# A change to a kernel

A Trainium2 kernel in raw Bass. Each change is traced through the code before it is run; then its result is given, and at the end why.

## The inputs

From the reference program:

~~~python
kernel_name = 'mk_adj_ffn_d1_adj_r2_9a0968'
~~~

The reference program's inputs, by name, type and shape:

~~~text
x: float32 [512, 128]
adj: int32 [512, 512]
L0_gnn_h_neigh: float32 [512, 128]
L0_gnn_Wq: float32 [128, 128]
L0_gnn_bq: float32 [128]
L0_gnn_Wk: float32 [128, 128]
L0_gnn_bk: float32 [128]
L0_gnn_Wv: float32 [128, 128]
L0_gnn_bv: float32 [128]
L0_gnn_Wo: float32 [128, 128]
L0_gnn_bo: float32 [128]
L0_gnn_E: float32 [2, 128]
L0_ffn_w1s: float32 [255, 128]
L0_ffn_b1s: float32 [255]
L0_ffn_w2s: float32 [255, 128, 128]
L0_ffn_b2s: float32 [255, 128]
~~~

## The kernel

This version passes the check below. Parts that the changes do not touch are left out, as marked.

~~~python
from contextlib import ExitStack
import concourse.bass as bass
from concourse import mybir
F32 = mybir.dt.float32
I32 = mybir.dt.int32
F16 = mybir.dt.float16
BF16 = mybir.dt.bfloat16
AX_X = mybir.AxisListType.X
ALU = mybir.AluOpType
ACT = mybir.ActivationFunctionType
P = 128
N_TOK = 512
N_NEIGH = 512
D = 128
HEADS = 8
DH = D // HEADS
TILES = N_TOK // P
NT = N_NEIGH // P
UNITS = TILES * HEADS
DEPTH = 7
LEVELS = DEPTH + 1
NODES = 2 ** LEVELS - 1
NODES_PAD = 2 ** LEVELS
LEAVES = 2 ** DEPTH
LEAF0 = LEAVES - 1
EPS = 1e-5
MASKED = 1e9
SCALE = float(DH) ** -0.5
RING = 4
W2_PARTS = 4
HALF = 4
STEP = 2 * HALF
DVE_BANKS = (0, 2, 3, 5, 7)
ACT_BANKS = (1, 4, 6)
DVE_SUMS = 3
POOL_SUMS = 2
SUMS = DVE_SUMS + POOL_SUMS
BIAS_BANK = 7
SUMMED_AFTER = ((), (0, 1), (2,), (3,))
STORED_AFTER = ((), (), (0, 1), (2, 3))
LAG = 2
QUAD = 4
SLOTS = 2 * QUAD
V_COLS = 32
TINY = 1e-30
LATE = (2, 6)
WARM_UP = 12
PARTS = 3
SIDE = 2
BANDS = 4
BAND = P // BANDS
PRODUCTS = ((0, 0), (0, 1), (1, 2))
SPLIT_AT = 3 * (NODES_PAD // W2_PARTS)
Q_SLICES = ((0, P), (P, N_TOK))
TILE_SLICES = tuple((lo // P, hi // P) for lo, hi in Q_SLICES)
GROUPS = ((0, 2), (2, 4))
WQ, WK, WV, WO = 0, SIDE, 2 * SIDE, 2 * SIDE + 1
BQ, BK, EDGE = 0, SIDE, 2 * SIDE
BIASES = 2 * D + NODES
BV, BO, B1 = 0, D, 2 * D
def entry_registers(engine, name):
    return [engine.alloc_register(f"{name}{i}") for i in range(STEP)]
def first_entries(engine, entry, nodes, s):
    engine.reg_load(entry[HALF:], nodes[0:1, s * NODES_PAD:s * NODES_PAD + HALF])
def entries_ahead(nc, engine, entry, nodes, at):
    at = nc.s_assert_within(at + HALF, HALF, TILES * NODES_PAD + HALF - STEP,
                            skip_runtime_bounds_check_because="at is a multiple of STEP inside the lists")
    engine.reg_load(entry, nodes[0:1, bass.ds(at, STEP)])
def node_at(engine, entry, j):
    return engine.snap(entry[(j + HALF) % STEP], min_val=0, max_val=NODES)
def list_lengths(nc, engine, entries):
    _, lengths = nc.values_load_multi_w_load_instructions(
        entries[0:1, 0:TILES], engines=(engine,), min_val=STEP, max_val=NODES_PAD)
    return lengths
def tile_turns(eng, lengths, entry, nodes, turn, after):
    start = STEP
    for s in range(TILES):
        end = eng.snap(lengths[s] + start)
        if entry is not None:
            first_entries(eng, entry, nodes, s)
        with eng.Fori(start, end, STEP) as e:
            turn(s, e, e - start + s * NODES_PAD)
        after(s, end)
        start = end
def gnn_ffn_kernel(nc, x, adj, neigh_t, w_t, cols, rows, w1_t, w2_t, b2, x1_rows, out):
    with ExitStack() as ctx:
        def sb(name, shape, dt=F32):
            return ctx.enter_context(nc.sbuf_tensor(name, shape, dt))
        def ps(name):
            return ctx.enter_context(nc.psum_tensor(name, [P, 512], F32))
        def sem(name):
            return ctx.enter_context(nc.semaphore(name))
        def view(tensor, lo, size, dt, pattern, **dims):
            return tensor.rearrange("p a n -> p (a n)").bitcast(dt)[:, lo:lo + size].rearrange(pattern, **dims)
        w2 = sb("w2", [P, NODES_PAD, D])
        x_sb = sb("x_sb", [P, TILES, D])
        mask = sb("mask", [P, TILES, N_NEIGH], BF16)
# ... lines 98 to 105 left out
        row_sb = sb("row_sb", [P, BIASES])
        w1_sb = sb("w1_sb", [P, NODES])
        b2_sb = sb("b2_sb", [P, 2, D])
        ident = sb("ident", [P, P])
        ones_h = sb("ones_h", [P, P], F16)
        before = sb("before", [P, P], F16)
# ... lines 112 to 150 left out
        entries = sb("entries", [1, TILES], I32)
# ... lines 152 to 163 left out
        slots = [spare[:, lo // D:(lo + N_NEIGH) // D, :].rearrange("p a n -> p (a n)") for lo in (0, 7168)
                 ] + [prob_t[:, i, :] for i in range(2)
                      ] + [spare[:, lo // D:(lo + N_NEIGH) // D, :].rearrange("p a n -> p (a n)")
                           for lo in (512, 1024, 1536, 2048)]
        perm = view(prob[:], 0, TILES * N_TOK, F16, "p (t s) -> p t s", s=N_TOK)
        chosen = view(prob[:], TILES * N_TOK, 2 * TILES * NODES_PAD, F16, "p (c k) -> p c k", c=2)
        nodes = row_room[0:1, :].bitcast(I32)
# ... lines 171 to 177 left out
        s_ps = ctx.enter_context(nc.psum_tensor("s_ps", [P, 4, 512], F32))
        score_ps = [s_ps[:, i, :] for i in range(RING)]
        turn_ps = [ps(f"turn_ps{i}") for i in range(2)]
# ... lines 181 to 183 left out
        back_ps = [b[:, 2 * P:4 * P].rearrange("p (h c) -> p h c", c=V_COLS) for b in (aux_ps, misc_ps)]
        product_ps = [s_ps[:, j, 0:D] for j in range(HALF)] + [
            b[:, 0:D] for b in (turn_ps[0], turn_ps[1], aux_ps, misc_ps)]
        x_in, adj_in, w_in, neigh_in = sem("x_in"), sem("adj_in"), sem("w_in"), sem("neigh_in")
        col_in, row_in, b2_zero, b2_in, w1_in = (
# ... lines 189 to 203 left out
        scored, masked, exped, turned, summed = (
            sem("scored"), sem("masked"), sem("exped"), sem("turned"), sem("summed"))
        moved = [sem(f"moved{i}") for i in range(2)]
        o_out, o_back, o_scaled, o_moved = sem("o_out"), sem("o_back"), sem("o_scaled"), sem("o_moved")
        vstep = sem("vstep")
# ... lines 209 to 213 left out
        placed, perm_ready, path_sorted, path_s_ready, h_sorted, hs_ready = (
            sem("placed"), sem("perm_ready"), sem("path_sorted"), sem("path_s_ready"), sem("h_sorted"),
            sem("hs_ready"))
        pos_ready, counts_moved, tokens_moved = sem("pos_ready"), sem("counts_moved"), sem("tokens_moved")
        tokens_sorted, counted, active_ready, ranked, chosen_ready, listed, lists_ready = (
            sem("tokens_sorted"), sem("counted"), sem("active_ready"), sem("ranked"), sem("chosen_ready"),
            sem("listed"), sem("lists_ready"))
        picked_ready, weighted, picked_split, weight_sorted, coef_ready, coef_turned, coef_t_ready = (
            sem("picked_ready"), sem("weighted"), sem("picked_split"), sem("weight_sorted"), sem("coef_ready"),
            sem("coef_turned"), sem("coef_t_ready"))
        x1_sorted, biased, bias_moved, acc_zero, zero_ready = (
            sem("x1_sorted"), sem("biased"), sem("bias_moved"), sem("acc_zero"), sem("zero_ready"))
        multiplied = [sem(f"multiplied{j}") for j in range(STEP)]
        added = [sem(f"added{i}") for i in range(len(DVE_BANKS))]
        scaled, pooled = ([sem(f"{what}{i}") for i in range(len(ACT_BANKS))] for what in ("scaled", "pooled"))
        tile_done, stored = sem("tile_done"), sem("stored")
        def emptied(j):
            return added[DVE_BANKS.index(j)] if j in DVE_BANKS else scaled[ACT_BANKS.index(j)]
        def moved_before(u):
            return (u + 1) // 2, u // 2
        block = ctx.enter_context(nc.Block())
        @block.sync
        def _(sp):
            sp.dma_start(x_sb[:], x.rearrange("(t p) d -> p t d", p=P)).then_inc(x_in, 16)
            sp.dma_start(msg[:], neigh_t).then_inc(neigh_in, 16)
            sp.dma_start(adj_sb, adj.rearrange("(t p) n -> p t n", p=P)).then_inc(adj_in, 16)
            sp.wait_ge(b2_zero, 1)
            sp.dma_start(b2_sb[:, 0, :], b2[0:P, :]).then_inc(b2_in, 16)
            sp.dma_start(b2_sb[0:NODES - P, 1, :], b2[P:NODES, :]).then_inc(b2_in, 16)
            sp.wait_ge(adj_in, 16)
            sp.wait_ge(w1_in, 16)
            per = NODES_PAD // W2_PARTS
            for i in range(W2_PARTS):
                n0, n1 = i * per, min((i + 1) * per, NODES)
                if n0 == SPLIT_AT:
                    sp.wait_ge(summed, UNITS // QUAD)
                sp.dma_start(w2[:, n0:n1, :], w2_t[:, n0 * D:n1 * D].rearrange("p (n o) -> p n o", o=D)
                             ).then_inc(w2_in[i], 16)
        @block.gpsimd
        def _(pool):
# ... lines 254 to 276 left out
            nc.gpsimd.memset(ones_h[:], 1.0).then_inc(consts2, 1)
            nc.gpsimd.memset(w2[:, NODES:NODES_PAD, :], 0.0).then_inc(consts2, 1)
            nc.gpsimd.memset(path[:], 0.0).then_inc(consts2, 1)
            nc.gpsimd.memset(before[:], 1.0).then_inc(consts2, 1)
# ... lines 281 to 284 left out
            nc.gpsimd.iota(count_row[:], [[1, N_TOK]], base=0, channel_multiplier=0,
                           allow_small_or_imprecise_dtypes=True).then_inc(consts2, 1)
            nc.gpsimd.iota(tile_row[:], [[P, TILES + 1]], base=0, channel_multiplier=0,
                           allow_small_or_imprecise_dtypes=True).then_inc(consts2, 1)
            nc.gpsimd.iota(node_col[:], [[P, 2]], base=-NODES, channel_multiplier=1,
                           allow_small_or_imprecise_dtypes=True).then_inc(consts2, 1)
            nc.gpsimd.iota(token_col[:], [[P, TILES]], base=0, channel_multiplier=1,
                           allow_small_or_imprecise_dtypes=True).then_inc(consts2, 1)
            for i, (t0, t1) in enumerate(GROUPS):
                pool.wait_ge(veps_ready, 3 + i)
# ... lines 295 to 300 left out
            for t in range(TILES):
                nc.gpsimd.indirect_dma_start(out=acc[:, 0, t, :], out_offset=None, in_=x1_rows,
                                             in_offset=bass.IndirectOffsetOnAxis(ap=token_s[:, t:t + 1], axis=0)
                                             ).then_inc(x1_sorted, 16)
            pool.wait_ge(lists_ready, 2)
            pool.wait_ge(acc_zero, SUMS - 1)
            def add_scaled(s, e, at):
                for i in range(len(ACT_BANKS)):
                    pool.wait_ge(scaled[i], e + STEP)
                    if i + POOL_SUMS < len(ACT_BANKS):
                        pool.wait_ge(pooled[i + POOL_SUMS], e)
                    if i >= POOL_SUMS:
                        pool.wait_ge(pooled[i - POOL_SUMS], e + STEP)
                    mine = acc[:, DVE_SUMS + i % POOL_SUMS, s, :]
                    nc.gpsimd.tensor_tensor(mine, mine, scaled_sb[:, i, :], ALU.add).then_inc(pooled[i], STEP)
            def store(s, end):
                for tile in STORED_AFTER[s]:
                    pool.wait_ge(tile_done, tile + 1)
                    nc.gpsimd.indirect_dma_start(out=out, out_offset=bass.IndirectOffsetOnAxis(
                        ap=token_s[:, tile:tile + 1], axis=0), in_=result[:, tile, :], in_offset=None
                                                 ).then_inc(stored, 16)
            tile_turns(nc.gpsimd, list_lengths(nc, pool.engine, entries), None, nodes, add_scaled, store)
            pool.wait_ge(stored, 16 * TILES)
        @block.scalar
        def _(act):
# ... lines 326 to 330 left out
            def keys(g):
                act.wait_ge(k_done, g + 1)
                nc.scalar.activation(k_0[:, g, :], score_ps[g], ACT.Identity, bias=col_sb[:, BK + g:BK + g + 1]
                                     ).then_inc(k_moved[g], 1)
                nc.scalar.activation(k_f[:, g, :], score_ps[g], ACT.Identity, bias=col_sb[:, BK + g:BK + g + 1]
                                     ).then_inc(k_moved[g], 1)
            def key_second(g):
                act.wait_ge(k_first[g], 2)
                nc.scalar.activation(k_1[:, g, :], k_r[:, g, :], ACT.Copy).then_inc(k_second[g], 1)
            def query(i, g, bank):
                lo, hi = Q_SLICES[i]
                act.wait_ge(q_done[i], (SIDE, g + 1)[i])
                nc.scalar.activation(q_f[:, g, lo:hi], bank, ACT.Identity, bias=bq_scaled[:, g:g + 1], scale=-SCALE
                                     ).then_inc(q_moved[i], 1)
            def query_first(i):
                lo, hi = Q_SLICES[i]
                act.wait_ge(q_moved[i], SIDE)
                nc.scalar.activation(q_st[:, 0, :, lo:hi], q_f[:, :, lo:hi], ACT.Copy).then_inc(q_first[i], 1)
            act.wait_ge(col_in, 16)
            keys(0)
            act.wait_ge(bq_ready, 1)
            for g in range(SIDE):
                query(0, g, turn_ps[1][:, g * P:(g + 1) * P])
            query_first(0)
            key_second(0)
            keys(1)
            def values_out(t):
                act.wait_ge(summed, 2 * (t + 1))
                nc.scalar.activation(o_t[:, (t % 2) * 2 * P:(t % 2 + 1) * 2 * P], o_ps[t % 2], ACT.Copy
                                     ).then_inc(o_out, 1)
            for u in range(UNITS + LAG):
                v = u - LAG
                if v >= 0 and v % 2 == 0:
                    act.wait_ge(turned, v + 1)
                    if v >= SLOTS:
                        act.wait_ge(summed, (v - SLOTS) // QUAD + 1)
                    nc.scalar.activation(slots[v % SLOTS], turn_ps[0][:], ACT.Copy).then_inc(moved[0], 1)
                if u < UNITS:
                    t, h = divmod(u, HEADS)
                    act.wait_ge(masked, u + 1)
                    nc.scalar.activation(prob[:, u % RING, :], prob[:, u % RING, :], ACT.Exp,
                                         bias=negmax[:, t, h:h + 1], scale=-1.0).then_inc(exped, 1)
                if u == 1:
                    key_second(1)
                if u == 2:
                    query(1, 0, misc_ps[:, P:])
                if u == 3:
                    query(1, 1, misc_ps[:, P:])
                    query_first(1)
                if u >= 13 and (u - 13) % HEADS == 0:
                    values_out((u - 13) // HEADS)
            values_out(TILES - 1)
            for i, (t0, t1) in enumerate(GROUPS):
                act.wait_ge(o_turned, i + 1)
                nc.scalar.activation(o_t[:, t0 * P:t1 * P], turn_ps[i][:, t0 * P:t1 * P], ACT.Copy
                                     ).then_inc(ot_ready, 1)
            act.wait_ge(x1_ready, len(GROUPS))
            act.dma_start(x1_rows.rearrange("(t p) d -> p t d", p=P), x1[:]).then_inc(x1_out, 16)
            for i, (t0, t1) in enumerate(GROUPS):
                act.wait_ge(h_turned, 3 + i)
                nc.scalar.activation(h_t[:, t0 * P:t1 * P], turn_ps[i][:, t0 * P:t1 * P], ACT.Copy
                                     ).then_inc(ht_ready, 1)
            act.preload_act_table(ACT.Gelu)
            act.wait_ge(zero_ready, 1)
            act.wait_ge(summed, UNITS // QUAD)
            for j in range(1, SUMS):
                nc.scalar.activation(acc[:, j], zero_col[:].unsqueeze(2).to_broadcast([P, TILES, D]), ACT.Copy
                                     ).then_inc(acc_zero, 1)
            act.wait_ge(picked_ready, 1)
            nc.scalar.activation(picked[:], picked[:], ACT.Abs).then_inc(weighted, 1)
            act.wait_ge(weighted, 1)
            nc.scalar.activation(picked[:], picked[:], ACT.Gelu).then_inc(weighted, 1)
            act.wait_ge(path_sorted, 1)
            nc.scalar.activation(path_s[:], s_ps[:, 2:4, :].rearrange("p b (s n) -> p (b s) n", n=NODES_PAD),
                                 ACT.Copy).then_inc(path_s_ready, 1)
            act.wait_ge(listed, 1)
            nc.scalar.activation(nodes[:, 0:TILES * NODES_PAD], s_ps[0:1, 0:2, :].rearrange("p a n -> p (a n)"), ACT.Copy,
                                 bias=float(NODES)).then_inc(lists_ready, 1)
            act.wait_ge(h_sorted, 1)
            nc.scalar.activation(hs_t[:], turn_ps[1][:], ACT.Copy).then_inc(hs_ready, 1)
            act.wait_ge(lists_ready, 2)
            lengths = list_lengths(nc, act.engine, entries)
            for c in range(2):
                act.wait_ge(coef_turned, c + 1)
                nc.scalar.activation(coef_t[:, c, :], (turn_ps[1], misc_ps)[c][:], ACT.Copy
                                     ).then_inc(coef_t_ready, 1)
            for i in range(len(ACT_BANKS)):
                act.sem_inc(scaled[i], STEP)
            entry = entry_registers(nc.scalar, "entry_act")
            def scale(s, e, at):
                for i, j in enumerate(ACT_BANKS):
                    if i and ACT_BANKS[i - 1] < HALF <= j:
                        entries_ahead(nc, nc.scalar, entry, nodes, at)
                    act.wait_ge(multiplied[j], e)
                    act.wait_ge(pooled[i], e)
                    nc.scalar.activation(scaled_sb[:, i, :], product_ps[j], ACT.Copy,
                                         scale=coef[:, s, bass.ds(node_at(nc.scalar, entry, j), 1)]
                                         ).then_inc(scaled[i], STEP)
            def move_biases(s, end):
                if s < len(GROUPS):
                    t0, t1 = GROUPS[s]
                    act.wait_ge(biased, s + 1)
                    nc.scalar.activation(acc[:, SUMS, t0:t1], misc_ps[:, t0 * D:t1 * D].rearrange(
                        "p (t d) -> p t d", d=D), ACT.Copy).then_inc(bias_moved, 1)
            tile_turns(nc.scalar, lengths, entry, nodes, scale, move_biases)
        @block.tensor
        def _(pe):
            def keep_busy(n):
                for _ in range(n):
                    nc.tensor.matmul(s_ps[:, 3, :], ones_h[:], count_row[:], start=True, stop=True)
            def transposes(bank, src, done, t0=0, t1=TILES):
                for t in range(t0, t1):
                    last = nc.tensor.transpose(bank[:, t * P:(t + 1) * P], src[:, t, :], ident[:])
                last.then_inc(done, 1)
            def queries(i, g, bank):
                lo, hi = Q_SLICES[i]
                nc.tensor.matmul(bank, w_sb[:, WQ + g, :], h_t[:, lo:hi], start=True, stop=True
                                 ).then_inc(q_done[i], 1)
            pe.wait_ge(idle_ready, 1)
            for _ in range(WARM_UP):
                nc.tensor.matmul(score_ps[3], idle[:, 0:P], idle, start=True, stop=True)
            pe.wait_ge(consts, 3)
            pe.wait_ge(w_in, 16)
            pe.wait_ge(msg_ready, 1)
            nc.tensor.matmul(score_ps[0], w_sb[:, WK, :], msg[:], start=True, stop=True).then_inc(k_done, 1)
            pe.wait_ge(h_ready, 1)
            transposes(turn_ps[0], h_sb, h_turned, *TILE_SLICES[0])
            nc.tensor.matmul(score_ps[1], w_sb[:, WK + 1, :], msg[:], start=True, stop=True).then_inc(k_done, 1)
            pe.wait_ge(ht_ready, 1)
            for g in range(SIDE):
                queries(0, g, turn_ps[1][:, g * P:(g + 1) * P])
            for m in range(NT):
                last = nc.tensor.matmul(score_ps[2][:, m * D:(m + 1) * D], msg[:, m * P:(m + 1) * P],
                                        w_sb[:, WV, :], start=True, stop=True)
            last.then_inc(v_done, 1)
            pe.wait_ge(h_ready, 2)
# ... lines 467 to 480 left out
                        pe.wait_ge(q_first[u // HEADS], 1)
                        pe.wait_ge(q_second[u // HEADS], 1)
                        pe.wait_ge(q_third[u // HEADS], 1)
                    if u == 2:
                        pe.wait_ge(v_ready, 1)
                for i, (k, q) in enumerate(PRODUCTS):
                    for u in units:
                        t, h = divmod(u, HEADS)
                        g, band = divmod(h, BANDS)
                        rows = slice(band * BAND, (band + 1) * BAND)
                        ins = nc.tensor.matmul(score_ps[u % RING], q_st[rows, q, g, t * P:(t + 1) * P],
                                               k_st[rows, k, g, :], start=(i == 0), stop=(i == len(PRODUCTS) - 1))
                        if i == len(PRODUCTS) - 1:
                            ins.then_inc(scored, 1)
            def weighted_values(quad, m):
                t, g = divmod(quad, 2)
                if m == 0:
                    for i in range(2):
                        pe.wait_ge(moved[i], 2 * (quad + 1))
                    if quad == 0:
                        pe.wait_ge(v_ready, 1)
                    if quad == 2:
                        pe.wait_ge(q_moved[1], SIDE)
                    if g == 0 and t >= 2:
                        pe.wait_ge(o_moved, t - 1)
                for j in range(QUAD):
                    h = g * QUAD + j
                    last = nc.tensor.matmul(o_ps[t % 2][j * V_COLS:(j + 1) * V_COLS, g * P:(g + 1) * P],
                                            v_st[:, m, h, :], slots[(quad * QUAD + j) % SLOTS][:, m * P:(m + 1) * P],
                                            start=(m == 0), stop=(m == NT - 1))
                if m == NT - 1:
                    last.then_inc(summed, 1)
            def values_back(t):
                pe.wait_ge(o_out, t + 1)
                for g in range(2):
                    lo = ((t % 2) * 2 + g) * P
                    last = nc.tensor.transpose((aux_ps, misc_ps)[t % 2][:, (2 + g) * P:(3 + g) * P],
                                               o_t[:, lo:lo + P], ident[:])
                last.then_inc(o_back, 1)
            scores(0)
            scores(1)
            for u in range(UNITS):
                if u >= 2 and u % 2 == 0 and u + 2 < UNITS and u not in LATE:
                    scores(u // 2 + 1)
                if u >= QUAD + 1:
                    weighted_values(*divmod(u - QUAD - 1, NT))
                if u >= 14 and (u - 14) % HEADS == 0:
                    values_back((u - 14) // HEADS)
                pe.wait_ge(exped, u + 1)
                if u >= 2:
                    pe.wait_ge(moved[u % 2], moved_before(u)[u % 2])
                if u == 1:
                    pe.wait_ge(q_moved[0], SIDE)
                for m in range(NT):
                    last = nc.tensor.transpose(turn_ps[u % 2][:, m * P:(m + 1) * P],
                                               prob[:, u % RING, m * P:(m + 1) * P], ident[:])
                last.then_inc(turned, 1)
                if u in (1, 2):
                    if u == 1:
                        pe.wait_ge(ht_ready, 2)
                    else:
                        pe.wait_ge(q_moved[1], 1)
                    queries(1, u - 1, misc_ps[:, P:])
                if u in LATE:
                    scores(u // 2 + 1)
            for step in range(UNITS - QUAD - 1, UNITS):
                weighted_values(*divmod(step, NT))
            pe.wait_ge(o_moved, GROUPS[0][1])
            transposes(turn_ps[0], o_sb, o_turned, *GROUPS[0])
            values_back(TILES - 1)
            pe.wait_ge(consts2, 10)
            keep_busy(2)
            pe.wait_ge(o_moved, TILES)
            transposes(turn_ps[1], o_sb, o_turned, *GROUPS[1])
            keep_busy(1)
            for i, (t0, t1) in enumerate(GROUPS):
                pe.wait_ge(ot_ready, i + 1)
                for t in range(t0, t1):
                    last = nc.tensor.matmul((misc_ps, aux_ps)[i][:, t * D:(t + 1) * D], o_t[:, t * P:(t + 1) * P],
                                            w_sb[:, WO, :], start=True, stop=True)
                last.then_inc(projected, 1)
            for i, (t0, t1) in enumerate(GROUPS):
                keep_busy((11, 3)[i])
                pe.wait_ge(h_ready, 3 + i)
                transposes(turn_ps[i], h_sb, h_turned, t0, t1)
            pe.wait_ge(w1_in, 16)
            for i, (t0, t1) in enumerate(GROUPS):
                pe.wait_ge(ht_ready, 3 + i)
                for t in range(t0, t1):
                    last = nc.tensor.matmul(s_ps[:, i, (t - t0) * NODES_PAD:(t - t0) * NODES_PAD + NODES],
                                            h_t[:, t * P:(t + 1) * P], w1_sb[:], start=True, stop=True)
                last.then_inc(node_scored, 1)
            keep_busy(13)
            pe.wait_ge(path_ready, 1)
            for t in range(TILES):
                last = nc.tensor.matmul(aux_ps[:, 0:1], path[:, t, LEAF0:NODES], ones_h[:, 0:1],
                                        start=(t == 0), stop=(t == TILES - 1))
            last.then_inc(leaves_counted, 1)
            keep_busy(1)
            pe.wait_ge(leaf_count_ready, 1)
            for t in range(TILES):
                dst = turn_ps[0][:, t * LEAVES:(t + 1) * LEAVES]
                nc.tensor.matmul(dst, leaf_count[:], before[:], start=True, stop=False)
                for other in range(t):
                    nc.tensor.matmul(dst, ones_h[:], path[:, other, LEAF0:NODES], start=False, stop=False)
                last = nc.tensor.matmul(dst, before[:], path[:, t, LEAF0:NODES], start=False, stop=True)
            last.then_inc(placed, 1)
            def by_order(dst, s, values, stop=True):
                n = len(values(0))
                for t in range(TILES):
                    for i, value in enumerate(values(t)):
                        last = nc.tensor.matmul(dst, perm[:, t, s * P:(s + 1) * P], value,
                                                start=(t == 0 and i == 0), stop=(t == TILES - 1 and i == n - 1))
                return last
# ... lines 595 to 602 left out
            pe.wait_ge(active_ready, 1)
            nc.tensor.matmul(misc_ps[:, 0:TILES], before[:], active_h[:, 0, :], start=True, stop=True)
            nc.tensor.matmul(misc_ps[:, TILES:2 * TILES], ones_h[:], active_h[:, 0, :], start=True, stop=False)
            nc.tensor.matmul(misc_ps[:, TILES:2 * TILES], before[:], active_h[:, 1, :], start=False, stop=True)
            for c in range(2):
                last = nc.tensor.matmul(misc_ps[0:1, 2 * TILES:3 * TILES], ones_h[:, 0:1], active_h[:, c, :],
# ... lines 609 to 612 left out
            for s in range(TILES):
                last = by_order(turn_ps[0][:, s:s + 1], s, lambda t: [token_col[:, t:t + 1]])
            last.then_inc(tokens_sorted, 1)
            for s in range(TILES):
                last = by_order(s_ps[:, 2 + s // 2, (s % 2) * NODES_PAD:(s % 2 + 1) * NODES_PAD], s,
                                lambda t: [path[:, t, :]])
            last.then_inc(path_sorted, 1)
# ... lines 620 to 630 left out
                                lambda t: [picked_p[:, t].rearrange("p i l -> p (i l)")])
            last.then_inc(weight_sorted, 1)
            pe.wait_ge(h_split, 2)
            for t in range(TILES):
                for i in range(2):
                    last = nc.tensor.matmul(turn_ps[1][:], h_p[:, t, i, :], perm[:, t, :],
                                            start=(t == 0 and i == 0), stop=(t == TILES - 1 and i == 1))
            last.then_inc(h_sorted, 1)
            for i in range(W2_PARTS):
                pe.wait_ge(w2_in[i], 16)
            pe.wait_ge(b2_in, 32)
            pe.wait_ge(lists_ready, 2)
            lengths = list_lengths(nc, pe.engine, entries)
            pe.wait_ge(tokens_moved, 1)
            pe.wait_ge(hs_ready, 1)
            pe.wait_ge(coef_ready, 1)
            for c in range(2):
                transposes((turn_ps[1], misc_ps)[c], coef[:, :, c * P:(c + 1) * P], coef_turned)
            entry = entry_registers(nc.tensor, "entry_pe")
            def products(s, e, at):
                for j in range(STEP):
                    if j == HALF:
                        entries_ahead(nc, nc.tensor, entry, nodes, at)
                    pe.wait_ge(emptied(j), e)
                    if s == 0 and j == HALF:
                        pe.wait_ge(coef_t_ready, 2)
                    if j == BIAS_BANK and 1 <= s <= len(GROUPS):
                        pe.wait_ge(bias_moved, s)
                    nc.tensor.matmul(product_ps[j], hs_t[:, s * P:(s + 1) * P],
                                     w2[:, bass.ds(node_at(nc.tensor, entry, j), 1), :
                                        ].rearrange("p n o -> p (n o)"), start=True, stop=True
                                     ).then_inc(multiplied[j], STEP)
            def biases(s, end):
                if s < len(GROUPS):
                    pe.wait_ge(emptied(BIAS_BANK), end)
                    for tile in range(*GROUPS[s]):
                        for c in range(2):
                            last = nc.tensor.matmul(misc_ps[:, tile * D:(tile + 1) * D],
                                                    coef_t[:, c, tile * P:(tile + 1) * P], b2_sb[:, c, :],
                                                    start=(c == 0), stop=(c == 1))
                    last.then_inc(biased, 1)
            tile_turns(nc.tensor, lengths, entry, nodes, products, biases)
        @block.vector
        def _(dve):
            steps = [0]
            def then(ins):
                steps[0] += 1
                ins.then_inc(vstep, 1)
                dve.wait_ge(vstep, steps[0])
            def statistics(src, t0=0, t1=TILES):
                for t in range(t0, t1):
                    ins = nc.vector.bn_stats(stats[:, t, :], src[:, t, :])
                then(ins)
                for t in range(t0, t1):
                    ins = nc.vector.bn_aggr(mv[:, t, :], stats[:, t, :])
                then(ins)
                nc.vector.tensor_scalar(veps[:, t0:t1], mv[:, t0:t1, 1], EPS, None, ALU.add).then_inc(veps_ready, 1)
            def normalise(src, nth, t0=0, t1=TILES):
                dve.wait_ge(rstd_ready, nth)
                for t in range(t0, t1):
                    ins = nc.vector.tensor_scalar(h_sb[:, t, :], src[:, t, :], mv[:, t, 0:1],
                                                  rstd[:, t:t + 1], ALU.subtract, ALU.mult)
                ins.then_inc(h_ready, 1)
            def split(src, parts, done, at=0):
                for i in range(len(parts)):
                    nc.vector.tensor_copy(parts[i], src).then_inc(done, 1)
                    at += 1
                    if i < len(parts) - 1:
                        dve.wait_ge(done, at)
                        nc.vector.tensor_tensor(src, src, parts[i], ALU.subtract).then_inc(done, 1)
                        at += 1
                        dve.wait_ge(done, at)
            def mixed(out, part, side, whole):
                return nc.vector.scalar_tensor_tensor(out=out, in0=part, scalar=side[:, 0:1], in1=whole,
                                                      op0=ALU.mult, op1=ALU.add)
            nc.vector.memset(idle, 0.0).then_inc(idle_ready, 1)
            dve.wait_ge(lane_ready, 1)
            then(nc.vector.tensor_scalar(odd[:], lane[:], BAND // 2, None, ALU.bitwise_and))
            nc.vector.tensor_scalar(from_odd[:], odd[:], 0.0, -1.0, ALU.is_gt, ALU.mult).then_inc(sides_ready, 1)
            nc.vector.tensor_scalar(from_even[:], odd[:], 0.0, -1.0, ALU.is_equal, ALU.mult).then_inc(sides_ready, 1)
            for i in range(len(DVE_BANKS)):
                dve.sem_inc(added[i], STEP)
            dve.wait_ge(col_in, 16)
            nc.vector.tensor_scalar(bq_scaled[:], col_sb[:, BQ:BQ + SIDE], -SCALE, None, ALU.mult).then_inc(bq_ready, 1)
            dve.wait_ge(x_in, 16)
            for t0, t1 in TILE_SLICES:
                statistics(x_sb, t0, t1)
            dve.wait_ge(neigh_in, 16)
            nc.vector.tensor_scalar(msg[:], msg[:], col_sb[:, EDGE:EDGE + 1], None, ALU.add).then_inc(msg_ready, 1)
            def turn_back(i, bank):
                lo, hi = Q_SLICES[i]
                dve.wait_ge(h_turned, i + 1)
                nc.vector.tensor_copy(h_t[:, lo:hi], bank).then_inc(ht_ready, 1)
            def keys_first(g):
                dve.wait_ge(k_moved[g], 2)
                mixed(k_st[:, 0, g, :], k_0[:, g, :], from_odd, k_f[:, g, :]).then_inc(k_first[g], 1)
                mixed(k_r[:, g, :], k_0[:, g, :], from_even, k_f[:, g, :]).then_inc(k_first[g], 1)
            def keys_third(g):
                dve.wait_ge(k_second[g], 1)
                dve.wait_ge(k_first[g], 2)
                mixed(k_st[:, 1, g, :], k_1[:, g, :], from_even, k_r[:, g, :]).then_inc(k_third[g], 1)
            def query_mixed(i):
                lo, hi = Q_SLICES[i]
                dve.wait_ge(q_first[i], 1)
                mixed(q_r[:, :, lo:hi], q_st[:, 0, :, lo:hi], from_odd, q_f[:, :, lo:hi]).then_inc(q_mixed[i], 1)
            def query_third(i):
                lo, hi = Q_SLICES[i]
                dve.wait_ge(q_second[i], 1)
                dve.wait_ge(q_mixed[i], 1)
                mixed(q_st[:, 2, :, lo:hi], q_st[:, 1, :, lo:hi], from_odd, q_r[:, :, lo:hi]).then_inc(q_third[i], 1)
            def masks(i):
                t0, t1 = TILE_SLICES[i]
                nc.vector.tensor_scalar(mask[:, t0:t1], adj_sb[:, t0:t1], 0.0, MASKED, ALU.is_equal, ALU.mult
                                        ).then_inc(mask_ready, 1)
# ... lines 745 to 763 left out
            def normalise_values(t):
                dve.wait_ge(o_back, t + 1)
                nc.vector.tensor_scalar(psums[:, t, :], back_ps[t % 2][:, :, DH], TINY, None, ALU.max
                                        ).then_inc(o_scaled, 1)
                dve.wait_ge(o_scaled, 2 * t + 1)
                nc.vector.reciprocal(psums[:, t, :], psums[:, t, :]).then_inc(o_scaled, 1)
                dve.wait_ge(o_scaled, 2 * t + 2)
                nc.vector.tensor_tensor(o_sb[:, t, :].rearrange("p (h c) -> p h c", c=DH), back_ps[t % 2][:, :, 0:DH],
                                        psums[:, t, :].unsqueeze(2).to_broadcast([P, HEADS, DH]), ALU.mult
                                        ).then_inc(o_moved, 1)
            for u in range(UNITS + LAG):
# ... lines 775 to 780 left out
                if u == 3:
                    keys_third(1)
                if u == 4:
                    masks(1)
                if u == 5:
                    query_mixed(1)
                if u == 7:
                    query_third(1)
                if u < UNITS:
                    t, h = divmod(u, HEADS)
                    dve.wait_ge(scored, u + 1)
                    if u >= RING:
                        dve.wait_ge(turned, u - RING + 1)
                    nc.vector.tensor_tensor_reduce(out=prob[:, u % RING, :], in0=score_ps[u % RING],
                                                   in1=mask[:, t, :], scale=1.0, scalar=0.5 * MASKED,
                                                   op0=ALU.add, op1=ALU.min,
                                                   accum_out=negmax[:, t, h:h + 1]).then_inc(masked, 1)
                v = u - LAG
                if v >= 0 and v % 2 == 1:
                    dve.wait_ge(turned, v + 1)
                    if v >= SLOTS:
                        dve.wait_ge(summed, (v - SLOTS) // QUAD + 1)
                    nc.vector.tensor_copy(slots[v % SLOTS], turn_ps[1][:]).then_inc(moved[1], 1)
                if u >= 15 and (u - 15) % HEADS == 0:
                    normalise_values((u - 15) // HEADS)
            normalise_values(TILES - 1)
            dve.wait_ge(x_biased, 1)
            for i, (t0, t1) in enumerate(GROUPS):
                dve.wait_ge(projected, i + 1)
                nc.vector.tensor_tensor(x1[:, t0:t1], x_sb[:, t0:t1], (misc_ps, aux_ps)[i][:, t0 * D:t1 * D
                                        ].rearrange("p (t d) -> p t d", d=D), ALU.add).then_inc(x1_ready, 1)
                dve.wait_ge(x1_ready, i + 1)
                statistics(x1, t0, t1)
            for i, (t0, t1) in enumerate(GROUPS):
                normalise(x1, 3 + i, t0, t1)
            dve.wait_ge(h_ready, 4)
            nc.vector.tensor_copy(h_p[:, :, 0, :], h_sb[:]).then_inc(h_split, 1)
            dve.wait_ge(h_split, 1)
            nc.vector.tensor_tensor(h_p[:, :, 1, :], h_sb[:], h_p[:, :, 0, :], ALU.subtract).then_inc(h_split, 1)
            node_scores = s_ps[:, 0:2, :].rearrange("p b (t n) -> p (b t) n", n=NODES_PAD)
            b1 = row_sb[:, B1:].unsqueeze(1)
            dve.wait_ge(consts2, 10)
            for i, (t0, t1) in enumerate(GROUPS):
                dve.wait_ge(node_scored, i + 1)
                then(nc.vector.tensor_tensor(scores_b[:, t0:t1, 0:LEAF0], node_scores[:, t0:t1, 0:LEAF0],
                                             b1[:, :, 0:LEAF0].to_broadcast([P, t1 - t0, LEAF0]), ALU.add))
                nc.vector.tensor_scalar(sides[:, t0:t1, 0:LEAF0, 0], scores_b[:, t0:t1, 0:LEAF0], 0.0, None,
                                        ALU.is_le)
                ins = nc.vector.tensor_scalar(sides[:, t0:t1, 0:LEAF0, 1], scores_b[:, t0:t1, 0:LEAF0], 0.0, None,
                                              ALU.is_gt)
            then(ins)
            for l in range(DEPTH):
                n, at = 2 ** l, 2 ** l - 1
                child = path[:, :, 2 * at + 1:2 * at + 1 + 2 * n].rearrange("p t (n c) -> p t n c", c=2)
                ins = nc.vector.tensor_tensor(child, sides[:, :, at:at + n, :], path[:, :, at:at + n].unsqueeze(3
                                              ).to_broadcast([P, TILES, n, 2]), ALU.mult)
                if l < DEPTH - 1:
# ... lines 838 to 840 left out
            nc.vector.tensor_copy(leaf_count[:], aux_ps[:, 0:1].to_broadcast([P, P])).then_inc(leaf_count_ready, 1)
            then(nc.vector.tensor_tensor(scores_b[:, :, LEAF0:NODES], node_scores[:, :, LEAF0:NODES],
                                         b1[:, :, LEAF0:NODES].to_broadcast([P, TILES, LEAVES]), ALU.add))
            dve.wait_ge(path_ready, 1)
            then(nc.vector.tensor_tensor(prod[:, :, 0:NODES], scores_b[:, :, 0:NODES], path[:, :, 0:NODES],
                                         ALU.mult))
            dve.wait_ge(placed, 1)
            then(nc.vector.tensor_tensor(place_l, turn_ps[0][:].rearrange("p (t n) -> p t n", n=LEAVES),
                                         path[:, :, LEAF0:NODES], ALU.mult))
            then(nc.vector.tensor_reduce(pos[:], place_l, AX_X, ALU.add))
            nc.vector.tensor_tensor(from_tile[:], pos[:].unsqueeze(2).to_broadcast([P, TILES, TILES + 1]),
# ... lines 852 to 867 left out
            dve.wait_ge(tokens_sorted, 1)
            nc.vector.tensor_copy(token_s[:], turn_ps[0][:, 0:TILES]).then_inc(tokens_moved, 1)
            dve.wait_ge(ranked, 1)
            then(nc.vector.tensor_copy(rank[:], misc_ps[:, 0:2 * TILES]))
# ... lines 872 to 879 left out
            then(nc.vector.tensor_scalar(turned_up[:], length, STEP - 1.0, None, ALU.add))
            nc.vector.tensor_scalar(entries[:], turned_up[:], -STEP, None, ALU.bitwise_and).then_inc(lists_ready, 1)
            dve.wait_ge(weighted, 2)
            split(picked[:], [picked_p[:, :, i, :] for i in range(PARTS)], picked_split)
# ... lines 884 to 887 left out
            for l in range(LEVELS):
                n = 2 ** l
                nc.vector.tensor_tensor(coef[:, :, n - 1:2 * n - 1], path_s[:, :, n - 1:2 * n - 1],
                                        weight_s[:, :, l:l + 1].to_broadcast([P, TILES, n]), ALU.mult)
            nc.vector.memset(coef[:, :, NODES:NODES_PAD], 0.0).then_inc(coef_ready, 1)
            dve.wait_ge(x1_sorted, 16 * TILES)
            dve.wait_ge(acc_zero, SUMS - 1)
            dve.wait_ge(lists_ready, 2)
            lengths = list_lengths(nc, dve.engine, entries)
            entry = entry_registers(nc.vector, "entry_dve")
            def add_up(s, e, at):
                for i, j in enumerate(DVE_BANKS):
                    if i and DVE_BANKS[i - 1] < HALF <= j:
# ... lines 901 to 904 left out
                    if i >= DVE_SUMS:
                        dve.wait_ge(added[i - DVE_SUMS], e + STEP)
                    mine = acc[:, i % DVE_SUMS, s, :]
                    nc.vector.scalar_tensor_tensor(
                        out=mine, in0=product_ps[j], scalar=coef[:, s, bass.ds(node_at(nc.vector, entry, j), 1)],
                        in1=mine, op0=ALU.mult, op1=ALU.add).then_inc(added[i], STEP)
            def sum_up(s, end):
                if not SUMMED_AFTER[s]:
                    return
                for i in range(len(DVE_BANKS) - DVE_SUMS, len(DVE_BANKS)):
                    dve.wait_ge(added[i], end)
                for i in range(len(ACT_BANKS) - POOL_SUMS, len(ACT_BANKS)):
                    dve.wait_ge(pooled[i], end)
                dve.wait_ge(bias_moved, min(s, len(GROUPS)))
                for tile in SUMMED_AFTER[s]:
                    nc.vector.tensor_reduce(result[:, tile, :], acc[:, :, tile, :].rearrange("p j d -> p d j"),
                                            AX_X, ALU.add).then_inc(tile_done, 1)
            tile_turns(nc.vector, lengths, entry, nodes, add_up, sum_up)
_INS = ("x", "adj", "neigh_t", "w_t", "cols", "rows", "w1_t", "w2_t", "b2")
def kernel(**inputs):
# ... lines 925 to 944 left out
    for name in _INS:
        a = np.ascontiguousarray(laid[name])
        arrays[f"in_{name}"] = a
        args.append(nc.dram_tensor(f"in_{name}", a.shape, mybir.dt.from_np(a.dtype), kind="ExternalInput").ap())
    args.append(nc.dram_tensor("x1_rows", (N_TOK, D), F32, kind="Internal").ap())
    args.append(nc.dram_tensor("out_x", (N_TOK, D), F32, kind="ExternalOutput").ap())
# ... lines 951 to 954 left out
~~~

## The check

Each version is built for the chip and then run in the instruction-level simulator with its race detector on. The run must end, and the outputs must be finite and agree with the reference within bounds. A version can fail by a data race, a semaphore race, a deadlock, NaN or inf, wrong values, a read of memory that it has not written, or a refusal by the build. The simulator fills memory that was never written with NaN and refuses most reads of bytes that still belong to an earlier tile.

## Change 1, to the kernel above

~~~diff
--- before.py
+++ after.py
@@ -229,8 +229,6 @@
         tile_done, stored = sem("tile_done"), sem("stored")
         def emptied(j):
             return added[DVE_BANKS.index(j)] if j in DVE_BANKS else scaled[ACT_BANKS.index(j)]
-        def moved_before(u):
-            return (u + 1) // 2, u // 2
         block = ctx.enter_context(nc.Block())
         @block.sync
         def _(sp):
@@ -360,11 +358,12 @@
                                      ).then_inc(o_out, 1)
             for u in range(UNITS + LAG):
                 v = u - LAG
-                if v >= 0 and v % 2 == 0:
+                if v >= 0:
                     act.wait_ge(turned, v + 1)
                     if v >= SLOTS:
                         act.wait_ge(summed, (v - SLOTS) // QUAD + 1)
-                    nc.scalar.activation(slots[v % SLOTS], turn_ps[0][:], ACT.Copy).then_inc(moved[0], 1)
+                    nc.scalar.activation(slots[v % SLOTS][:, 0:2 * P], turn_ps[v % 2][:, 0:2 * P], ACT.Copy
+                                         ).then_inc(moved[0], 1)
                 if u < UNITS:
                     t, h = divmod(u, HEADS)
                     act.wait_ge(masked, u + 1)
@@ -496,7 +495,7 @@
                 t, g = divmod(quad, 2)
                 if m == 0:
                     for i in range(2):
-                        pe.wait_ge(moved[i], 2 * (quad + 1))
+                        pe.wait_ge(moved[i], QUAD * (quad + 1))
                     if quad == 0:
                         pe.wait_ge(v_ready, 1)
                     if quad == 2:
@@ -528,7 +527,8 @@
                     values_back((u - 14) // HEADS)
                 pe.wait_ge(exped, u + 1)
                 if u >= 2:
-                    pe.wait_ge(moved[u % 2], moved_before(u)[u % 2])
+                    for i in range(2):
+                        pe.wait_ge(moved[i], u - 1)
                 if u == 1:
                     pe.wait_ge(q_moved[0], SIDE)
                 for m in range(NT):
@@ -796,11 +796,11 @@
                                                    op0=ALU.add, op1=ALU.min,
                                                    accum_out=negmax[:, t, h:h + 1]).then_inc(masked, 1)
                 v = u - LAG
-                if v >= 0 and v % 2 == 1:
+                if v >= 0:
                     dve.wait_ge(turned, v + 1)
                     if v >= SLOTS:
                         dve.wait_ge(summed, (v - SLOTS) // QUAD + 1)
-                    nc.vector.tensor_copy(slots[v % SLOTS], turn_ps[1][:]).then_inc(moved[1], 1)
+                    nc.vector.tensor_copy(slots[v % SLOTS][:, 2 * P:], turn_ps[v % 2][:, 2 * P:]).then_inc(moved[1], 1)
                 if u >= 15 and (u - 15) % HEADS == 0:
                     normalise_values((u - 15) // HEADS)
             normalise_values(TILES - 1)
~~~

### Trace

1. The diff, hunk by hunk.
 - Hunk 1 removes `moved_before`, whose only printed use goes in hunk 4.
 - Hunk 2, ScalarE: the copy now runs for every `v >= 0`. It reads `turn_ps[v % 2][:, 0:2 * P]`, writes `slots[v % SLOTS][:, 0:2 * P]` and increments `moved[0]`.
 - Hunk 3, TensorE: `weighted_values` waits for `QUAD * (quad + 1)` on both `moved` semaphores instead of `2 * (quad + 1)`.
 - Hunk 4, TensorE: before the transposes of unit u >= 2 there are two waits, `moved[0]` and `moved[1]`, each for `u - 1`.
 - Hunk 5, VectorE: the copy now runs for every `v >= 0`. It reads `turn_ps[v % 2][:, 2 * P:]`, writes `slots[v % SLOTS][:, 2 * P:]` and increments `moved[1]`.

2. Shapes and operands. `turn_ps[i]` is `[P, 512]` F32, one 2 KiB bank. The ranges 0:256 and 256:512 cover it exactly. Each slot is 512 columns wide, so its halves are also 256 columns each. ScalarE and VectorE may both read PSUM and write SBUF, with fp32 at aligned starts. No space is added, and the operands are legal.

3. Counts at turn bank reuse. After moving v, ScalarE has `moved[0] = v + 1` and VectorE has `moved[1] = v + 1`. Unit u reuses the bank of unit u - 2, whose two moves make each count u - 1.
 - At u=2 both waits ask for 1, which is unit 0.
 - At u=3 both ask for 2, which is unit 1.
 - At u=17 both ask for 16, which is unit 15.
 - At u=31 both ask for 30, which is unit 29.
 TensorE therefore never writes a bank that either reader still reads. This closes with `pe.wait_ge(moved[i], u - 1)`.

4. Counts for the slots. Quad 0 needs units 0 to 3 and waits for 4 on both. Quad 3 needs units up to 15 and waits for 16. Quad 7 waits for 32, the final count from `range(UNITS + LAG)` with v up to 31. Both halves of each slot are then written before `slots[...][:, m * P:(m + 1) * P]` is read, for m=0,1 (ScalarE) and m=2,3 (VectorE).

5. Slot reuse. Unit 8 reuses slot 0, and both engines wait for `summed >= 1`, the end of quad 0. Unit 9 waits for the same value, unit 12 waits for 2, and unit 31 waits for `(31 - 8) // 4 + 1 = 6`, which is quad 5, the last reader of slots 4 to 7 before quad 7. The old readers are finished on both engines. This closes with `act.wait_ge(summed, (v - SLOTS) // QUAD + 1)` and its VectorE twin.

6. Can the additional waits deadlock?
 - ScalarE trip 2 waits `turned >= 1`, which comes from TensorE u=0 and needs only `exped >= 1` from ScalarE trip 0.
 - VectorE trip 2 waits for the same value after masking unit 2. The initial `scores(0)` and `scores(1)` are intended to supply units 0 to 3.
 - TensorE u=2 needs both unit 0 moves, then transposes and waits `q_moved[1] >= 1`. ScalarE gives that in trip 2 after `queries(1, 0, ...)` at TensorE u=1.
 - ScalarE trip 3 moves unit 1, then `query(1, 1, ...)` waits for the second query. That query follows the u=2 transposes, which need unit 0 only.
 - No cycle appears in these printed steps. `scores` is partly left out, so its hidden waits are not judged.

7. A middle trip and the late scores. In the schedule, `u in LATE` puts units 4 and 5 after the u=2 transposes, and units 8 and 9 after the u=6 transposes. The u=6 transposes need moves of unit 4, made in trip 6 of each engine. VectorE trip 6 needs `scored >= 7`, and units 6 and 7 are issued at u=4. At u=13, quad 2 starts and needs counts of 12, so unit 11 moved in trip 13. VectorE trip 13 needs `scored >= 14`, and `scores(7)` at u=12 issues units 14 and 15 after 12 and 13 were issued at u=10. ScalarE trip 13 moves unit 11 before `values_out(0)`, whose `summed >= 2` came at TensorE u=12. This closes too.

8. The tail. ScalarE and VectorE trips 32 and 33 move units 30 and 31. Units 30 and 31 wait `turned >= 31` and `>= 32`, from transposes that need moves of 28 and 29 only. TensorE then runs steps 27 to 31, and quad 7 waits for 32 on both. The later `transposes(turn_ps[0], o_sb, ...)` and `transposes(turn_ps[1], ...)` come after those waits in program order, so both readers have left both banks.

9. Semaphore meaning. `moved[0]` has only ScalarE increments here and `moved[1]` only VectorE ones, each from one strict FIFO queue. Each threshold names a single prefix of moves, and no different increment can satisfy one of them.

10. What orders the two readers of one bank? ScalarE has `act.wait_ge(turned, v + 1)` and then reads `turn_ps[v % 2][:, 0:2 * P]`. VectorE has `dve.wait_ge(turned, v + 1)` and then reads `turn_ps[v % 2][:, 2 * P:]`. For v=0 both are released by the same increment, `turned = 1`, and both read all 128 partitions of the `turn_ps[0]` bank. ScalarE never waits on `moved[1]` before this read and VectorE never waits on `moved[0]`. The only waits on `moved` in the changed region are TensorE's, after both reads. No chain orders ScalarE's read of unit v against VectorE's read of unit v.

11. Do disjoint columns help? The Trainium skill, on PSUM, says collisions are by bank and 32-partition quadrant rather than address. It says ScalarE-read with VectorE-read raises `PSUM_COLLISION` even at disjoint columns, with readers mostly getting wrong data. Columns 0:256 and 256:512 lie in the same bank, and all four quadrants are shared. In the former code, even units on `turn_ps[0]` went to ScalarE and odd units on `turn_ps[1]` went to VectorE, so these copies never shared a bank. The change removes that separation.

12. How near in time are they? Before unit v's move, ScalarE has finished the exponential of v + 1, and VectorE has masked v + 2. The two can meet in any of 32 units, and a 256-column read lasts over 200 ns on either engine. Overlap is schedule dependent in any one unit but unordered in all. The remaining doubt is whether the checker treats a read beside a read as a bank conflict. Byte overlap alone would not show it, since both sides only read and their SBUF outputs are disjoint.

13. Weighing. Counts, slot reuse, bank reuse by TensorE and progress all close. The one open item is the pair of unordered reads of one PSUM bank, first met at unit 0. It is a bank conflict by the chip's rule, and no other fault precedes it. The forecast is a data race of the bank conflict kind, with a pass possible if read against read is not reported.

Verdict before the run: it fails with a data race (chance of passing: 36 in 100).

### Result

The version failed with a data race.

~~~text
PsumBankConflict: PSUM bank conflict (core 0): Activation READ(turn_ps0) and the earlier DVE READ(turn_ps0) both use PSUM bank 4, partitions 0-31, and nothing orders them: the earlier instruction is DVE instruction #39 and engine Activation is only synchronized with DVE instructions through #35.
Prior Instruction I-1993 : DVE TensorCopy wait:S[turned]>=1 out=[dt.float32@w2_set+24832:[[32768, 128], [1, 256]]] in=[dt.float32@turn_ps0_set+256:[[512, 128], [1, 256]]]  update:S[moved1]++1
Current Instruction I-289 : ACT Activation wait:S[turned]>=1 out=[dt.float32@w2_set+24576:[[32768, 128], [1, 256]]] in=[dt.float32@turn_ps0_set:[[512, 128], [1, 256]], 0, 1, 0] func=ActivationFunctionType.Copy  update:S[moved0]++1
~~~

## Trying a fix

Steps 10 and 11 found this: DVE #39 and I-289 are both freed by `turned` >= 1 and read bank 4, `turn_ps0`, with Activation synchronised only through DVE #35. A repair must make one reader wait for the other; ScalarE waits for `moved[1]`, so it also follows VectorE's earlier reads.

~~~diff
--- before.py
+++ after.py
@@ -361,4 +361,5 @@
                 if v >= 0:
                     act.wait_ge(turned, v + 1)
+                    act.wait_ge(moved[1], v + 1)
                     if v >= SLOTS:
                         act.wait_ge(summed, (v - SLOTS) // QUAD + 1)
~~~

`moved[1] >= v + 1` puts each VectorE read before ScalarE's read of that bank, and TensorE already waits for both before rewriting it. The new wait needs VectorE trip v + 2, whose masking needs scores issued two units earlier or after the late transposes; these need only earlier ScalarE trips, so no cycle shows. Left-out waits and what the slots overlay remain the risk, a modest one. Chance of passing: 86 in 100.

The patched version passed the check.

The run confirms that one wait on `moved[1]` clears the conflict and that it makes no deadlock with the left-out waits in the simulator; nothing ran on a chip. The patch cures the fault but gives up the overlap of the two reads of a unit. "whose masking needs scores issued two units earlier" is inexact: unit 7's scores come at u=4, units 0 to 3's before the loop, and trips 32 and 33 mask nothing. "A repair must make one reader wait for the other" is too strict: keeping the two readers in different banks, as the code before the change does, also removes the conflict.

## Why change 1 failed

The rule comes from the skill page on PSUM: accesses by two different engines to one bank and 32-partition quadrant must not coincide, two reads at disjoint columns included.

Before the change, parity kept these copies apart: ScalarE read only `turn_ps[0]`, VectorE only `turn_ps[1]`.

A chip would be harmed whenever the reads overlap. This kernel was not run on a chip.

The trace in hindsight. The forecast was right, and steps 10 and 11 decided it.

Step 12 is false at the end of the loop: "VectorE has masked v + 2" holds only through v=29, since units end at 31. "ScalarE has finished the exponential of v + 1" holds only through v=30. The first conflict, at v=0, is unaffected.

The result settles step 12's doubt: the checker does report a read beside a read.

Step 6's supply of units 0 to 3 rested on the partly left-out `scores`. Step 2's width of 512 for every slot rested in part on the unprinted shape of `prob_t`. The patched version, which keeps the half-width copies and the new counts, ran to its end and passed, so neither gap hid a fault that the check finds.

To carry over. When two engines access PSUM, as where an evacuation is split by columns between ScalarE and VectorE, check that the two accesses, reads included, are ordered or lie in different banks or quadrants. A shared start wait and later waits on TensorE do not order the two readers.
